# A change to a kernel

A Trainium2 kernel in raw Bass. Each change is traced through the code before it is run; then its result is given, and at the end why.

## The inputs

The reference program's inputs, by name, type and shape:

~~~text
x: float32 [4, 512, 512]
ctx_1024: float32 [4, 512, 256]
L0_xattn_Wq: float32 [128, 256]
L0_xattn_bq: float32 [128]
L0_xattn_Wk: float32 [128, 256]
L0_xattn_bk: float32 [128]
L0_ffn_ln1_w: float32 [512]
L0_ffn_ln2_w: float32 [512]
L0_ffn_wq: float32 [512, 2048]
L0_ffn_wk: float32 [512, 2048]
L0_ffn_wv: float32 [512, 2048]
L0_ffn_wo: float32 [2048, 512]
L0_ffn_gate_w: float32 [16, 512]
L0_ffn_eg_w: float32 [16, 352, 512]
L0_ffn_eu_w: float32 [16, 352, 512]
L0_ffn_ed_w: float32 [16, 512, 352]
L0_ffn_sg_w: float32 [704, 512]
L0_ffn_su_w: float32 [704, 512]
L0_ffn_sd_w: float32 [512, 704]
~~~

## The kernel

This version passes the check below. Parts that the changes do not touch are left out, as marked.

~~~python
from contextlib import ExitStack
import concourse.bass as bass
from concourse import mybir
F32 = mybir.dt.float32
F32R = mybir.dt.float32r
BF16 = mybir.dt.bfloat16
I32 = mybir.dt.int32
U32 = mybir.dt.uint32
ALU = mybir.AluOpType
ACT = mybir.ActivationFunctionType
AX = mybir.AxisListType
P = 128
NB = 4
S = 512
D = 512
DC = D // P
C = 256
CC = C // P
ST = S // P
T = NB * S
TT = T // P
H = 16
HD = 128
HP = H // 2
E = 16
TOPK = 6
I = 352
NSH = 2
NE = E + NSH
IT = [(0, 128), (128, 128), (256, 96)]
BT = 256
NBLOCKS = (T * TOPK + E * (BT - 1)) // BT // 2 * 2 + 2
SLOTS = NBLOCKS * BT
# ... lines 34 to 37 left out
ONE = 1
def matmul3(nc, out, lhs, rhs, start, stop):
    nc.tensor.matmul(out, lhs[0], rhs[0], start=start, stop=False)
    nc.tensor.matmul(out, lhs[0], rhs[1], start=False, stop=False)
    return nc.tensor.matmul(out, lhs[1], rhs[0], start=False, stop=stop)
# ... lines 43 to 48 left out
def constants(nc, sem, ident, ident16, causal, neg_half, eps):
    made = sem("const_made")
    with nc.Block() as block:
        @block.gpsimd
        def _(pool):
# ... lines 54 to 56 left out
            nc.gpsimd.memset(eps[:, 0, :], LN_EPS).then_inc(made, 1)
            nc.gpsimd.memset(eps[:, 1, :], RMS_EPS).then_inc(made, 1)
            pool.wait_ge(made, 5)
            nc.gpsimd.affine_select(out=ident[:], in_=ident[:], compare_op=ALU.not_equal, fill=1.0, base=0,
                                    pattern=[[-1, P]], channel_multiplier=1).then_inc(made, 1)
            nc.gpsimd.affine_select(out=causal[:], in_=causal[:], compare_op=ALU.is_ge, fill=MASKED, base=0,
# ... lines 63 to 76 stand in the diff
        xT = [sb(f"xT_{s}", [P, ST, S], F32R) for s in ("hi", "lo")]
        aT = [w[:, 0:ST * S].rearrange("p (j m) -> p j m", j=ST) for w in space]
        prob = sb("prob1", [P, ST, S])
        norm = sb("norm1", [P, ST, S])
# ... lines 81 to 88 left out
        rinv = sb("rinv1", [P, ST])
        ps_qk, ps_e = ps[0:2], ps[2:4] + ps[0:2]
# ... lines 91 to 97 stand in the diff
        pe_t, act_t, dve_t = sem("pe_t1"), sem("act_t1"), sem("dve_t1")
        pe_e, dve_max, act_exp = sem("pe_e1"), sem("dve_max1"), sem("act_exp1")
        dve_ri, act_nrm = sem("dve_ri1"), sem("act_nrm")
        pe_m, dve_x1 = sem("pe_m"), sem("dve_x1")
        pool_s1, act_hs, dve_h = sem("pool_s1"), sem("act_hs"), sem("dve_h1")
        x_tile = lambda n: 3 * ST * n - ST if n else 0
        h_tile = lambda n: 3 * ST * (n + 1) - (ST if n == NB - 1 else 0)
        a_tile = lambda n: 3 * ST * n + ST
        block = ctx.enter_context(nc.Block())
# ... lines 107 to 120 stand in the diff
                if n + 2 < NB:
                    sp.wait_ge(spilled[u], 16)
                    sp.wait_ge(act_hs, ST * (n + 1))
                    sp.dma_start(X[u][:], x[n + 2]).then_inc(ld_x[u], 16)
# ... lines 125 to 127 left out
        def _(pool):
            done = [0]
            def step(out, a, b, op):
                done[0] += 1
                nc.gpsimd.tensor_tensor(out, a, b, op).then_inc(pool_c, 1)
                pool.wait_ge(pool_c, done[0])
            def deviation(k, ready):
# ... lines 135 to 138 left out
                nc.gpsimd.tensor_tensor(shift[:, k, :], shift[:, k, :], rstd[:, k, :], ALU.mult).then_inc(ready, 1)
            def of_x(n):
                pool.wait_ge(dve_mv, ST * (n + 1))
                deviation(0, pool_x)
# ... lines 143 to 149 stand in the diff
                    low_feat(n + 1)
# ... lines 151 to 158 left out
        def _(pe):
            def transposed(src, i, k):
                if k >= ST:
                    pe.wait_ge(dve_t, k - ST + 1)
                for j in range(ST):
                    last = nc.tensor.transpose(ps_t[i][:, j * P:(j + 1) * P], src[:, i, j * P:(j + 1) * P], ident[:])
                last.then_inc(pe_t, 1)
            def normed_rows(n):
                for i in range(ST):
                    pe.wait_ge(dve_h, ST * n + i + 1)
# ... lines 169 to 176 stand in the diff
                        last = matmul3(nc, ps_qk[m][:], [w[:, m, c, :] for w in w_s], [f[:, c, :] for f in feat_s],
                                       c == 0, c == CC - 1)
                    last.then_inc(pe_qk, 1)
# ... lines 180 to 202 left out
        def _(act):
# ... lines 204 to 218 left out
            def normed_x1(n):
                act.wait_ge(pool_s1, n + 1)
                for i in range(ST):
                    nc.scalar.activation(HS[:, (ST * n + i) * D:(ST * n + i + 1) * D], X[n % 2][:, i, :], ACT.Identity,
                                         bias=shift[:, 1, i:i + 1], scale=rstd[:, 1, i:i + 1]).then_inc(act_hs, 1)
# ... lines 224 to 230 stand in the diff
            high_feat(0)
# ... lines 232 to 258 left out
        def _(dve):
# ... lines 260 to 270 left out
            def normed(n, i):
                row = slice((ST * n + i) * D, (ST * n + i + 1) * D)
                dve.wait_ge(act_hs, ST * n + i + 1)
                nc.vector.scalar_tensor_tensor(out=norm[:, i, :], in0=HS[:, row], scalar=rms[:, i:i + 1],
                                               in1=ln1b[:], op0=ALU.mult, op1=ALU.mult).then_inc(dve_h, 1)
            def low_of_rows(n):
                for i in range(ST):
                    w = slice((ST * n + i) * P, (ST * n + i + 1) * P)
                    low_of_tile(hT[1][:, :, w], hT[0][:, :, w], i, h_tile(n) + i)
            dve.wait_ge(ld_w, 16)
# ... lines 281 to 286 stand in the diff
                    dve.wait_ge(act_qk, 2 * n + m + 1)
                    nc.vector.scalar_tensor_tensor(out=qkT[1][:, m, :], in0=ps_qk[m][:], scalar=bias[:, m:m + 1],
                                                   in1=qkT[0][:, m, :].bitcast(F32), op0=ALU.add,
                                                   op1=ALU.subtract).then_inc(dve_qk, 1)
# ... lines 291 to 309 left out
                for i in range(ST):
# ... lines 311 to 313 left out
                    nc.vector.bn_stats(st6[:, 1, i, :], X[n % 2][:, i, :]).then_inc(dve_st1, 1)
# ... lines 315 to 317 left out
            dve.wait_ge(pool_x1, NB)
# ... lines 319 to 331 stand in the diff
        v_s = [sb(f"v_{s}", [P, TT, 2 * HD], F32R) for s in ("hi", "lo")]
        qkT = [sb(f"qkT_{s}", [P, 2, S], F32R) for s in ("hi", "lo")]
        prob = [sb(f"prob_{i}", [P, (i + 1) * P]) for i in range(ST)]
        pT = [w[:, 0:ST * S].rearrange("p (j t) -> p j t", j=ST) for w in space]
# ... lines 336 to 339 left out
        zero = sb("zero", [P, 1])
        ps_t, ps_p, ps_w = ps[2:4], ps[4:6], ps[6:8] + ps[2:4]
        ps_s = [ps_p[1], ps_p[0], ps[1], ps[0]]
        TILES = list(reversed(range(ST)))
        ps_o = ps_t[0]
# ... lines 345 to 351 stand in the diff
        pe_s, dve_max, act_exp = count("pe_s"), count("dve_max"), count("act_exp")
# ... lines 353 to 359 stand in the diff
        block = ctx.enter_context(nc.Block())
        @block.sync
# ... lines 362 to 393 stand in the diff
                    if job == 0:
                        pool.wait_ge(pe_qk, ONE + 2 * STEPS * g)
                    elif job == 1:
# ... lines 397 to 403 left out
        def _(pe):
            def project(hh, b, m, c):
                last = matmul3(nc, ps_p[m][:], [w[:, m, c, :] for w in wqk_s[hh]],
                               [h[:, c, b * S:(b + 1) * S] for h in hT], c == 0, c == DC - 1)
                if c == DC - 1:
                    last.then_inc(pe_qk, 1)
            def output(s, i, n):
# ... lines 411 to 423 stand in the diff
                    else:
                        pe.wait_ge(dve_v, ONE + VG * g + v - 1)
                    for k in range(2):
                        for c in range(DC):
                            last = matmul3(nc, ps_p[v % 2][:, k * 2 * HD:(k + 1) * 2 * HD],
# ... lines 429 to 431 left out
                for s in range(STEPS):
# ... lines 433 to 436 left out
                    for i in TILES:
# ... lines 438 to 440 left out
                                [k[:, 1, 0:width[i]] for k in qkT], True, False)
# ... lines 442 to 455 stand in the diff
                    for k, i in enumerate(TILES):
# ... lines 457 to 460 left out
                        for j in range(i + 1):
                            last = nc.tensor.transpose(ps_t[k % 2][:, j * P:(j + 1) * P], prob[i][:, j * P:(j + 1) * P], ident[:])
# ... lines 463 to 466 left out
                    for j in range(ST):
# ... lines 468 to 475 left out
                        last = nc.tensor.matmul(o, v_hi, p_lo, start=False, stop=j == ST - 1)
                    last.then_inc(pe_o, 1)
# ... lines 478 to 481 left out
        def _(act):
# ... lines 483 to 489 stand in the diff
                for v in range(VG):
                    act.wait_ge(pe_v, ONE + VG * g + v + 1)
                    nc.scalar.copy(v_s[0][:, 2 * v:2 * v + 2, :],
# ... lines 493 to 498 stand in the diff
                                             bias=negmax[:, s % 2, i:i + 1],
                                             accum_out=rsum[:, s % 2, i:i + 1]).then_inc(act_exp, 1)
                    high_qk(0, 2 * n + 3)
                    for k, i in enumerate(TILES):
# ... lines 503 to 509 left out
        def _(dve):
# ... lines 511 to 515 left out
            def add_output(s, n):
                dve.wait_ge(dve_ri, ONE + n)
                dve.wait_ge(dve_acc, ONE + ST * n)
                for i in range(ST):
                    tile = (s - 1) % NB * ST + i
                    dve.wait_ge(pe_w, ONE + ST * n + i + 1)
# ... lines 522 to 528 stand in the diff
                for v in range(VG):
                    dve.wait_ge(act_v, ONE + VG * g + v + 1)
                    nc.vector.tensor_tensor(v_s[1][:, 2 * v:2 * v + 2, :], ps_p[v % 2][:].rearrange("p (k n) -> p k n", k=2),
# ... lines 532 to 537 stand in the diff
                                                ALU.max, negate=True).then_inc(dve_max, 1)
# ... lines 539 to 552 left out
def normed_again(nc, sem, ps, ident, neg_half, eps, HS, hT, logits, rows, pad_rows, ln2, gateT, spill, space, wgu0):
    NG = TT // ST
    GU = 2 * DC * I
    PIECE = GU // NG
    with ExitStack() as ctx:
        sb = lambda name, shape, dt=F32: ctx.enter_context(nc.sbuf_tensor(name, shape, dt))
# ... lines 559 to 561 left out
        gate_s = [sb(f"gate_{s}", [P, DC, P], F32R) for s in ("hi", "lo")]
# ... lines 563 to 569 left out
        w_raw = sb("w_raw3", [P, GU])
        w_s = space
# ... lines 572 to 574 left out
        pool_z, act_g, dve_g, act_w, pool_w = sem("pool_z"), sem("act_g"), sem("dve_g"), sem("act_w3"), sem("pool_w3")
        dve_st, dve_mv, pool_c, pool_r = sem("dve_st3"), sem("dve_mv3"), sem("pool_c3"), sem("pool_r3")
        dve_h, pe_t, act_t, dve_t = sem("dve_h3"), sem("pe_t3"), sem("act_t3"), sem("dve_t3")
# ... lines 578 to 602 left out
            def step(out, a, b, op):
                done[0] += 1
                nc.gpsimd.tensor_tensor(out, a, b, op).then_inc(pool_c, 1)
                pool.wait_ge(pool_c, done[0])
# ... lines 607 to 710 left out
def shared_expert(nc, sem, ps, ident, HS, hT, logits, token_of, weight_of, expert_of, first_wgu,
# ... lines 712 to 714 left out
    JOBS, POOL_JOBS = 6, 3
    NI = len(IT)
    wgu = all_wgu[E:NE]
    with ExitStack() as ctx:
        sb = lambda name, shape, dt=F32: ctx.enter_context(nc.sbuf_tensor(name, shape, dt))
        raw = sb("wx_raw", [P, NI * D])
        wgu_s = [first_wgu, [sb(f"wgu_1{s}", [P, 2, DC, I], F32R) for s in ("hi", "lo")]]
        wdn_s = [sb(f"wdn_{s}", [P, NI, D], F32R) for s in ("hi", "lo")]
        hh = [[sb(f"hh_{k}{s}", [P, NI, S], F32R) for s in ("hi", "lo")] for k in range(2)]
        silu = sb("silu", [P, S])
        prod = sb("prod", [P, S])
# ... lines 726 to 731 left out
        before = sb("before", [P, P], BF16)
# ... lines 733 to 747 left out
        ps_g, ps_u, ps_d, ps_r, ps_c = ps[0:2], ps[2:4], ps[4:6], ps[6], ps[7]
        ld_w, pool_hi, pool_lo, pool_0 = sem("ld_w4"), sem("pool_hi4"), sem("pool_lo4"), sem("pool_04")
        pe_g, pe_u, act_s, dve_p, act_h, dve_h = (sem(k) for k in ("pe_g", "pe_u", "act_s", "dve_p", "act_h4", "dve_h4"))
        pe_d, dve_acc, stored = sem("pe_d"), sem("dve_acc4"), sem("stored")
        dve_r, dve_c, act_e, pe_r = sem("dve_r"), sem("dve_c"), sem("act_e"), sem("pe_r")
        pool_f, ld_f, scattered, ld_t, pe_tt, dve_tt = (sem(k) for k in ("pool_f", "ld_f4", "scattered", "ld_t", "pe_tt", "dve_tt"))
# ... lines 754 to 759 left out
            def load(src):
                sp.dma_start(raw[:, 0:src.shape[-1]], src).then_inc(ld_w, 16)
# ... lines 762 to 820 left out
            def down(n):
                if n == 0:
                    pe.wait_ge(pool_lo, 1)
                elif n == NBLK:
                    pe.wait_ge(dve_late, 1)
                pe.wait_ge(dve_h, NI * (n + 1))
                for i in range(ST):
                    if ST * n + i >= 2:
                        pe.wait_ge(dve_acc, ST * n + i - 1)
                    for c, (_, w) in enumerate(IT):
                        last = matmul3(nc, ps_d[i % 2][:], [h[0:w, c, i * P:(i + 1) * P] for h in hh[n % 2]],
                                       [x[0:w, c, :] for x in wdn_s], c == 0, c == NI - 1)
                    last.then_inc(pe_d, 1)
# ... lines 834 to 883 left out
            def step(ins):
                done[0] += 1
                ins.then_inc(dve_c, 1)
                dve.wait_ge(dve_c, done[0])
# ... lines 888 to 988 left out
def add_down(nc, dve, n, HS, ps_d, pe_d, dve_acc, NBLK):
    if n:
        dve.wait_ge(dve_acc, ST * n)
    for i in range(ST):
# ... lines 993 to 995 left out
        nc.vector.tensor_tensor(hs, ps_d[i % 2][:], hs, ALU.add).then_inc(dve_acc, 1)
def routed_experts(nc, sem, ps, ident, token_of, weight_of, expert_of, rows, first_wgu, wgu, wdn, out):
    NI = len(IT)
    HALVES = BT // P
# ... lines 1000 to 1005 stand in the diff
        counters, count = counting(sem)
        gu_raw = [sb(f"gu_raw{q}", [P, GU]) for q in range(2)]
        dn_raw = [sb(f"dn_raw{q}", [P, DN]) for q in range(2)]
        gu_s = [first_wgu, [sb(f"gu_1{s}", [P, 2, DC, I], F32R) for s in ("hi", "lo")]]
        dn_s = [[sb(f"dn_{q}{s}", [P, NI, D], F32R) for s in ("hi", "lo")] for q in range(2)]
        xg = [sb(f"xg{q}", [P, HALVES, D]) for q in range(2)]
        xT = [[sb(f"xT5_{q}{s}", [P, DC, BT], F32R) for s in ("hi", "lo")] for q in range(2)]
        hh = [[sb(f"hh5_{q}{s}", [P, NI, BT], F32R) for s in ("hi", "lo")] for q in range(2)]
        silu = [sb(f"silu5_{k}", [P, BT]) for k in range(2)]
        prod = [sb(f"prod5_{k}", [P, BT]) for k in range(2)]
        y = [sb(f"y{q}", [P, HALVES, D]) for q in range(2)]
        gidx = [[sb(f"gidx{q}{h}", [P, 1], U32) for h in range(HALVES)] for q in range(2)]
        sidx = [[sb(f"sidx{q}{h}", [P, 1], U32) for h in range(HALVES)] for q in range(2)]
        carry = sb("carry5", [P, 1])
        STARTS = 3
        begin = sb("begin", [P, STARTS])
        FIRST = 16 * STARTS
        SPLIT = ONE + PIECES
# ... lines 1024 to 1030 stand in the diff
        block = ctx.enter_context(nc.Block())
        def gu_piece(buf, k):
            return buf.rearrange("p m c i -> p (m c i)")[:, k * GU // GUP:(k + 1) * GU // GUP]
        @block.sync
        def _(sp):
            def expert(n):
# ... lines 1037 to 1050 stand in the diff
                for h in range(HALVES):
                    nc.gpsimd.indirect_dma_start(xg[q][:, h, :], None, rows, bass.IndirectOffsetOnAxis(ap=gidx[q][h][:], axis=0),
                                                 bounds_check=T + BT - 1, oob_is_err=True).then_inc(ld_x[q], 16)
            def scatter(q):
                for h in range(HALVES):
                    nc.gpsimd.indirect_dma_start(out, bass.IndirectOffsetOnAxis(ap=sidx[q][h][:], axis=0), y[q][:, h, :], None,
                                                 bounds_check=T + BT - 1, oob_is_err=True,
                                                 compute_op=ALU.add).then_inc(added, 16)
            def take_waits(done):
                pool.wait_ge(pool_c, ONE + done)
                nc.gpsimd.tensor_tensor(carry[:], ident[:, 0:1], ident[:, 0:1], ALU.add).then_inc(pool_c, 1)
# ... lines 1062 to 1077 stand in the diff
                    pool.wait_ge(pe_x, ONE + HALVES * (n + 1))
                    take_waits(2 * n)
                    gather(q)
                    pool.wait_ge(dve_y, ONE + HALVES * n)
# ... lines 1082 to 1094 stand in the diff
                for h in range(HALVES):
# ... lines 1096 to 1126 stand in the diff
                act.wait_ge(pe_x, ONE + HALVES * (n + 1) + h + 1)
                nc.scalar.copy(xT[q][0][:, :, h * P:(h + 1) * P], ps_t[h][:].rearrange("p (j t) -> p j t", j=DC)).then_inc(act_x, 1)
            def high_gu(q, k):
# ... lines 1130 to 1169 stand in the diff
                dve.wait_ge(act_x, ONE + HALVES * (n + 1) + h + 1)
                w = slice(h * P, (h + 1) * P)
                nc.vector.tensor_tensor(xT[q][1][:, :, w], ps_t[h][:].rearrange("p (j t) -> p j t", j=DC),
                                        xT[q][0][:, :, w].bitcast(F32), ALU.subtract).then_inc(dve_x, 1)
            def low_gu(q, k, done):
                dve.wait_ge(act_w, ONE + done)
                nc.vector.tensor_tensor(gu_piece(gu_s[q][1][:], k), gu_raw[q][:, k * GU // GUP:(k + 1) * GU // GUP],
                                        gu_piece(gu_s[q][0][:], k).bitcast(F32), ALU.subtract).then_inc(dve_w, 1)
            def low_dn(q, c, done):
                dve.wait_ge(act_w, ONE + done)
                nc.vector.tensor_tensor(dn_s[q][1][:, c, :], dn_raw[q][:, c * D:(c + 1) * D],
                                        dn_s[q][0][:, c, :].bitcast(F32), ALU.subtract).then_inc(dve_w, 1)
            for q in range(2):
                for h in range(HALVES):
# ... lines 1184 to 1237 stand in the diff
        sem = lambda name: ctx.enter_context(nc.semaphore(name))
        spill = nc.dram_tensor("x1_spill", [NB, P, ST, D], F32, kind="Internal").ap()
        rows = nc.dram_tensor("normed_rows", [T + BT, D], F32, kind="Internal").ap()
# ... lines 1241 to 1243 left out
        ident = sb("ident", [P, P])
        ident16 = sb("ident16", [P, P], BF16)
        causal = sb("causal", [P, P], BF16)
        neg_half = sb("neg_half", [P, ST])
        eps = sb("eps", [P, 2, ST])
        ps = [ctx.enter_context(nc.psum_tensor(f"ps{k}", [P, 512], F32)) for k in range(8)]
        constants(nc, sem, ident, ident16, causal, neg_half, eps)
        token_of = sb("token_of", [P, SLOTS // P + 8], U32)
        weight_of = sb("weight_of", [P, SLOTS // P + 2])
        expert_of = sb("expert_of", [1, NEXP], I32)
        space = [sb(f"space_{s}", [P, 2 * DC * I], F32R) for s in ("hi", "lo")]
        first_wgu = [w[:].rearrange("p (m c i) -> p m c i", m=2, c=DC) for w in space]
# ... lines 1256 to 1263 stand in the diff
            shared_expert(nc, sem, ps, ident, HS, hT, logits, token_of, weight_of, expert_of, first_wgu, wgu, wdn[E:NE],
                          table, tiled(out), pads(out))
        routed_experts(nc, sem, ps, ident, token_of, weight_of, expert_of, rows, first_wgu, wgu, wdn, out)
# ... lines 1267 to 1274 left out
    down = np.concatenate([w("ed_w").transpose(0, 2, 1), w("sd_w").T.reshape(NSH, I, D)])
    down = np.concatenate([down, np.zeros((NE, len(IT) * P - I, D), np.float32)], axis=1)
# ... lines 1277 to 1300 left out
~~~

## The check

Each version is built for the chip and then run in the instruction-level simulator with its race detector on. The run must end, and the outputs must be finite and agree with the reference within bounds. A version can fail by a data race, a semaphore race, a deadlock, NaN or inf, wrong values, a read of memory that it has not written, or a refusal by the build. The simulator fills memory that was never written with NaN and refuses most reads of bytes that still belong to an earlier tile.

## Change 1, to the kernel above

~~~diff
--- before.py
+++ after.py
@@ -63,14 +63,15 @@
                                     pattern=[[-1, P]], channel_multiplier=1).then_inc(made, 1)
             pool.wait_ge(made, 7)
             nc.gpsimd.tensor_copy(ident16[:], ident[:]).then_inc(made, 1)
-def cross_attention(nc, sem, ps, ident, neg_half, eps, HS, hT, space, x, ctxT, wqkT, bqk, ln1, spill):
+def cross_attention(nc, sem, ps, ident, neg_half, eps, HS, hT, space, x, ctxT, wqkT, bqk, ln1, spill,
+                    next_raw, next_w, ld_next):
     with ExitStack() as ctx:
         sb = lambda name, shape, dt=F32: ctx.enter_context(nc.sbuf_tensor(name, shape, dt))
         X = [sb(f"x_{u}", [P, ST, S]) for u in range(2)]
         feat = [sb(f"feat_{u}", [P, CC, S]) for u in range(2)]
         feat_s = [sb(f"feat_{s}", [P, CC, S], F32R) for s in ("hi", "lo")]
         w_raw = sb("wqk_raw", [P, 2, CC, P])
-        w_s = [sb(f"wqk1_{s}", [P, 2, CC, P], F32R) for s in ("hi", "lo")]
+        w_s = [w[:, ST * S:ST * S + 2 * CC * P].rearrange("p (m c n) -> p m c n", m=2, c=CC) for w in space]
         bias = sb("bqk", [P, 2])
         ln1b = sb("ln1b", [P, D])
         qkT = [sb(f"qkT1_{s}", [P, 2, S], F32R) for s in ("hi", "lo")]
@@ -91,7 +92,8 @@
         ps_t = ps_m = ps[4:8]
         ld_w, ld_b, ld_x, ld_f = sem("ld_w"), sem("ld_b"), [sem(f"ld_x{u}") for u in range(2)], [sem(f"ld_f{u}") for u in range(2)]
         spilled = [sem(f"spilled{u}") for u in range(2)]
-        act_w, dve_w, act_f, pool_f = sem("act_w1"), sem("dve_w1"), sem("act_f"), sem("pool_f1")
+        act_w, dve_w = sem("act_w1"), sem("dve_w1")
+        act_f, dve_f, pool_f = sem("act_f"), sem("dve_f1"), sem("pool_f1")
         pe_qk, act_qk, dve_qk = sem("pe_qk1"), sem("act_qk1"), sem("dve_qk1")
         dve_st, dve_mv, pool_x, act_xn = sem("dve_st"), sem("dve_mv"), sem("pool_x"), sem("act_xn")
         dve_st1, dve_mv1, pool_x1, pool_c = sem("dve_st1"), sem("dve_mv1"), sem("pool_x1"), sem("pool_c1")
@@ -107,14 +109,19 @@
         @block.sync
         def _(sp):
             sp.dma_start(w_raw[:], wqkT).then_inc(ld_w, 16)
-            sp.dma_start(feat[0][:], ctxT[0]).then_inc(ld_f[0], 16)
+            sp.dma_start(X[0][:], x[0]).then_inc(ld_x[0], 16)
             sp.dma_start(ln1b[:], ln1.partition_broadcast(P)).then_inc(ld_b, 16)
             sp.dma_start(feat[1][:], ctxT[1]).then_inc(ld_f[1], 16)
             sp.dma_start(X[1][:], x[1]).then_inc(ld_x[1], 16)
+            for raw, src, landed in zip(next_raw, next_w, ld_next):
+                sp.dma_start(raw[:], src).then_inc(landed, 16)
             for n in range(NB):
                 u = n % 2
                 if n + 2 < NB:
-                    sp.wait_ge(pool_f, n + 1)
+                    if n:
+                        sp.wait_ge(pool_f, n)
+                    else:
+                        sp.wait_ge(dve_f, 1)
                     sp.dma_start(feat[u][:], ctxT[n + 2]).then_inc(ld_f[u], 16)
                 sp.wait_ge(dve_x1, ST * (n + 1))
                 sp.dma_start(spill[n], X[u][:]).then_inc(spilled[u], 16)
@@ -143,7 +150,6 @@
             def low_feat(n):
                 pool.wait_ge(act_f, n + 1)
                 nc.gpsimd.tensor_tensor(feat_s[1][:], feat[n % 2][:], feat_s[0][:].bitcast(F32), ALU.subtract).then_inc(pool_f, 1)
-            low_feat(0)
             of_x(0)
             for n in range(NB):
                 if n + 1 < NB:
@@ -169,8 +175,10 @@
                     transposed(norm, i, h_tile(n) + i)
             pe.wait_ge(dve_w, 1)
             for n in range(NB):
-                pe.wait_ge(pool_f, n + 1)
-                if n:
+                if n == 0:
+                    pe.wait_ge(dve_f, 1)
+                else:
+                    pe.wait_ge(pool_f, n)
                     pe.wait_ge(act_exp, ST * n)
                 for m in range(2):
                     for c in range(CC):
@@ -224,7 +232,7 @@
             def normed_rows(n):
                 for i in range(ST):
                     high_of_tile(hT[0][:, :, (ST * n + i) * P:(ST * n + i + 1) * P], i, h_tile(n) + i)
-            act.dma_start(X[0][:], x[0]).then_inc(ld_x[0], 16)
+            act.dma_start(feat[0][:], ctxT[0]).then_inc(ld_f[0], 16)
             act.dma_start(bias[:], bqk).then_inc(ld_b, 16)
             act.wait_ge(ld_w, 16)
             nc.scalar.copy(w_s[0][:], w_raw[:]).then_inc(act_w, 1)
@@ -281,6 +289,8 @@
             dve.wait_ge(act_w, 1)
             nc.vector.tensor_tensor(w_s[1][:], w_raw[:], w_s[0][:].bitcast(F32), ALU.subtract).then_inc(dve_w, 1)
             statistics(0)
+            dve.wait_ge(act_f, 1)
+            nc.vector.tensor_tensor(feat_s[1][:], feat[0][:], feat_s[0][:].bitcast(F32), ALU.subtract).then_inc(dve_f, 1)
             dve.wait_ge(ld_b, 32)
             for n in range(NB):
                 for m in range(2):
@@ -319,13 +329,12 @@
             for i in range(ST):
                 normed(NB - 1, i)
             low_of_rows(NB - 1)
-def self_attention(nc, sem, ps, ident, ident16, causal, HS, hT, space, wqk, wv, wo):
+def self_attention(nc, sem, ps, ident, ident16, causal, HS, hT, space, raw, ld_raw, wqk, wv, wo):
     STEPS = 2 * NB
     VG = TT // 2
     with ExitStack() as ctx:
         sb = lambda name, shape, dt=F32: ctx.enter_context(nc.sbuf_tensor(name, shape, dt))
         counters, count = counting(sem)
-        raw = [sb(f"w_raw{r}", [P, 1024]) for r in range(2)]
         wqk_s = [[sb(f"wqk_{hh}{s}", [P, 2, DC, HD], F32R) for s in ("hi", "lo")] for hh in range(2)]
         wv_s = [sb(f"wv_{s}", [P, DC, 2 * HD], F32R) for s in ("hi", "lo")]
         wo_s = [sb(f"wo_{s}", [P, 2, D], F32R) for s in ("hi", "lo")]
@@ -345,7 +354,7 @@
         SCALE = float(HD) ** -0.5
         width = [max(2, i + 1) * P for i in range(ST)]
         first = [0, P, 2 * P, 2 * P]
-        ld_raw = [sem(f"ld_raw{r}") for r in range(2)]
+        act_first, dve_first = sem("act_first"), sem("dve_first")
         pool_hi, pool_lo, pool_0 = count("pool_hi"), count("pool_lo"), sem("pool_0")
         pe_qk, act_qk, dve_qk = count("pe_qk"), count("act_qk"), count("dve_qk")
         pe_v, act_v, dve_v = count("pe_v"), count("act_v"), count("dve_v")
@@ -353,7 +362,7 @@
         pe_t, act_t, dve_t = count("pe_t"), count("act_t"), count("dve_t")
         pe_o, act_o, dve_o = count("pe_o"), count("act_o"), count("dve_o")
         dve_ri, pe_w, dve_acc = count("dve_ri"), count("pe_w"), count("dve_acc")
-        JOBS, EARLY = 4, 2
+        JOBS, EARLY = 4, 1
         flat_qk = [[w[:].rearrange("p a c n -> p (a c n)") for w in wqk_s[hh]] for hh in range(2)]
         flat_v = [w[:].rearrange("p c n -> p (c n)") for w in wv_s]
         flat_o = [w[:].rearrange("p a n -> p (a n)") for w in wo_s]
@@ -362,32 +371,29 @@
         def _(sp):
             def load(r, src):
                 sp.dma_start(raw[r][:], src.rearrange("a p n -> p (a n)")).then_inc(ld_raw[r], 16)
-            load(0, wqk[0:1])
-            load(1, wv[0:1])
+            sp.wait_ge(dve_first, 1)
             with sp.Fori(0, HP) as g:
                 for job in range(JOBS):
                     src = [wqk[bass.ds(2 * g + 1, 1)], wo[bass.ds(g, 1)], wqk[bass.ds(2 * g + 2, 1)], wv[bass.ds(g + 1, 1)]][job]
-                    sp.wait_ge(pool_lo, ONE + JOBS * g + job + 1)
+                    sp.wait_ge(pool_lo, ONE + JOBS * g + job)
                     load(job % 2, src)
         @block.gpsimd
         def _(pool):
             for counter in counters:
                 nc.gpsimd.sem_inc(counter, ONE)
+            def split(r, dst, done):
+                nc.gpsimd.tensor_tensor(dst[0], raw[r][:], zero[:].to_broadcast([P, 1024]), ALU.add).then_inc(pool_hi, 1)
+                pool.wait_ge(pool_hi, ONE + done + 1)
+                nc.gpsimd.tensor_tensor(dst[1], raw[r][:], dst[0].bitcast(F32), ALU.subtract).then_inc(pool_lo, 1)
+            nc.gpsimd.memset(zero[:], 0.0).then_inc(pool_0, 1)
+            pool.wait_ge(pool_0, 1)
+            pool.wait_ge(ld_raw[1], 16)
+            split(1, flat_v, 0)
             for buf in oT + wo_s:
                 nc.gpsimd.memset(buf[:].bitcast(F32), 0.0).then_inc(pool_0, 1)
             for buf in pT:
                 nc.gpsimd.memset(buf[:].bitcast(F32), 0.0).then_inc(pool_0, 1)
             nc.gpsimd.memset(rinv[:], 0.0).then_inc(pool_0, 1)
-            nc.gpsimd.memset(zero[:], 0.0).then_inc(pool_0, 1)
-            pool.wait_ge(pool_0, 8)
-            def split(r, dst, done):
-                nc.gpsimd.tensor_tensor(dst[0], raw[r][:], zero[:].to_broadcast([P, 1024]), ALU.add).then_inc(pool_hi, 1)
-                pool.wait_ge(pool_hi, ONE + done + 1)
-                nc.gpsimd.tensor_tensor(dst[1], raw[r][:], dst[0].bitcast(F32), ALU.subtract).then_inc(pool_lo, 1)
-            pool.wait_ge(ld_raw[0], 16)
-            split(0, flat_qk[0], 0)
-            pool.wait_ge(ld_raw[1], 16)
-            split(1, flat_v, 1)
             with pool.Fori(0, HP) as g:
                 for job in range(JOBS):
                     pool.wait_ge(ld_raw[job % 2], 32 * g + 16 * (job // 2) + 32)
@@ -411,13 +417,13 @@
                 hh = (s - 1) % STEPS // NB
                 matmul3(nc, ps_w[i][:], [o[:, i * P:(i + 1) * P] for o in oT], [w[:, hh, :] for w in wo_s],
                         True, True).then_inc(pe_w, 1)
-            pe.wait_ge(pool_0, 8)
-            pe.wait_ge(pool_lo, ONE + 1)
+            pe.wait_ge(pool_0, 1)
+            pe.wait_ge(dve_first, 1)
             for m in range(2):
                 for c in range(DC):
                     project(0, 0, m, c)
             with pe.Fori(0, HP) as g:
-                pe.wait_ge(pool_lo, ONE + JOBS * g + 2)
+                pe.wait_ge(pool_lo, ONE + JOBS * g + EARLY)
                 for v in range(VG):
                     if v < 2:
                         pe.wait_ge(dve_qk, ONE + 2 * STEPS * g + v + 1)
@@ -442,14 +448,16 @@
                         nc.tensor.matmul(ps_s[i][:, i * P:(i + 1) * P], ident16[:], causal[:],
                                          start=False, stop=True).then_inc(pe_s, 1)
                     pe.wait_ge(dve_o, ONE + n)
-                    if s == 1:
-                        pe.wait_ge(pool_lo, ONE + JOBS * g + 4)
+                    if s == 0:
+                        pe.wait_ge(pool_0, 8)
+                    elif s == 1:
+                        pe.wait_ge(pool_lo, ONE + JOBS * g + EARLY + 2)
                     for i in range(ST):
                         output(s, i, n)
                     if s + 1 == NB:
-                        pe.wait_ge(pool_lo, ONE + JOBS * g + 3)
+                        pe.wait_ge(pool_lo, ONE + JOBS * g + EARLY + 1)
                     elif s + 1 == STEPS:
-                        pe.wait_ge(pool_lo, ONE + JOBS * g + 5)
+                        pe.wait_ge(pool_lo, ONE + JOBS * g + EARLY + 3)
                     pe.wait_ge(act_exp, ONE + ST * n + ST)
                     for c in range(DC):
                         project(*nxt, 0, c)
@@ -483,7 +491,9 @@
             def high_qk(m, done):
                 act.wait_ge(pe_qk, ONE + done)
                 nc.scalar.mul(qkT[0][:, m, :], ps_p[m][:], SCALE if m == 0 else 1.0).then_inc(act_qk, 1)
-            act.wait_ge(pool_0, 8)
+            act.wait_ge(pool_0, 1)
+            act.wait_ge(ld_raw[0], 16)
+            nc.scalar.copy(flat_qk[0][0], raw[0][:]).then_inc(act_first, 1)
             high_qk(0, 1)
             high_qk(1, 2)
             with act.Fori(0, HP) as g:
@@ -493,6 +503,8 @@
                                    ps_p[v % 2][:].rearrange("p (k n) -> p k n", k=2)).then_inc(act_v, 1)
                 for s in range(STEPS):
                     n = STEPS * g + s
+                    if s == 0:
+                        act.wait_ge(pool_0, 8)
                     for k, i in enumerate(TILES):
                         act.wait_ge(dve_max, ONE + ST * n + k + 1)
                         nc.scalar.activation(prob[i][:], ps_s[i][:, 0:(i + 1) * P], ACT.Exp,
@@ -522,7 +534,10 @@
                     hs = HS[:, tile * D:(tile + 1) * D]
                     nc.vector.scalar_tensor_tensor(out=hs, in0=ps_w[i][:], scalar=rinv[:, (s - 1) % 2, i:i + 1],
                                                    in1=hs, op0=ALU.mult, op1=ALU.add).then_inc(dve_acc, 1)
-            dve.wait_ge(pool_0, 8)
+            dve.wait_ge(pool_0, 1)
+            dve.wait_ge(ld_raw[0], 16)
+            dve.wait_ge(act_first, 1)
+            nc.vector.tensor_tensor(flat_qk[0][1], raw[0][:], flat_qk[0][0].bitcast(F32), ALU.subtract).then_inc(dve_first, 1)
             low_qk(0, 1)
             low_qk(1, 2)
             with dve.Fori(0, HP) as g:
@@ -532,6 +547,8 @@
                                             v_s[0][:, 2 * v:2 * v + 2, :].bitcast(F32), ALU.subtract).then_inc(dve_v, 1)
                 for s in range(STEPS):
                     n = STEPS * g + s
+                    if s == 0:
+                        dve.wait_ge(pool_0, 8)
                     for k, i in enumerate(TILES):
                         dve.wait_ge(pe_s, ONE + ST * n + k + 1)
                         nc.vector.tensor_reduce(negmax[:, s % 2, i:i + 1], ps_s[i][:, 0:(i + 1) * P], AX.X,
@@ -1000,6 +1017,7 @@
     GU, DN = 2 * DC * I, NI * D
     GUP, DNP = 4, NI
     PIECES = GUP + DNP
+    TURNS = NBLOCKS // 2 - 1
     assert HALVES == 2 and NBLOCKS % 2 == 0
     with ExitStack() as ctx:
         sb = lambda name, shape, dt=F32: ctx.enter_context(nc.sbuf_tensor(name, shape, dt))
@@ -1024,7 +1042,7 @@
         ps_g, ps_u, ps_t, ps_d = ps[0:2], ps[2:4], ps[4:6], ps[6:8]
         ld_gu, ld_dn, ld_x = ([sem(f"{k}{q}") for q in range(2)] for k in ("ld_gu", "ld_dn", "ld_xg"))
         added, pool_c = sem("added"), count("pool_c5")
-        pool_0 = sem("pool_05")
+        pool_0, dve_0 = sem("pool_05"), sem("dve_05")
         act_w, dve_w, act_x, dve_x, pe_x = (count(k) for k in ("act_w5", "dve_w5", "act_x", "dve_x", "pe_x"))
         pe_g, pe_u, act_s, dve_p, act_h, dve_h = (count(k) for k in ("pe_g5", "pe_u5", "act_s5", "dve_p5", "act_h5", "dve_h5"))
         pe_d, dve_y, dve_i = count("pe_d5"), count("dve_y"), count("dve_i")
@@ -1037,14 +1055,17 @@
                 return sp.value_load(expert_of[0:1, n], min_val=0, max_val=E - 1)
             def load(buf, src, e, landed):
                 sp.dma_start(buf[:], src[bass.ds(e, 1)].rearrange("a p n -> p (a n)")).then_inc(landed, 16)
-            with sp.Fori(0, NBLOCKS // 2) as g:
+            def step(g, q, more=True):
+                n = 2 * g + q
+                this = expert(bass.ds(n, 1))
+                sp.wait_ge(dve_w, SPLIT + PIECES * (n - 1))
+                load(dn_raw[q], wdn, this, ld_dn[q])
+                if more:
+                    load(gu_raw[1 - q], wgu, expert(bass.ds(n + 1, 1)), ld_gu[1 - q])
+            with sp.Fori(0, TURNS) as g:
                 for q in range(2):
-                    n = 2 * g + q
-                    this, following = expert(bass.ds(n, 1)), expert(bass.ds(n + 1, 1))
-                    sp.wait_ge(dve_w, SPLIT + PIECES * (n - 1))
-                    load(dn_raw[q], wdn, this, ld_dn[q])
-                    load(gu_raw[1 - q], wgu, following, ld_gu[1 - q])
-            sp.wait_ge(ld_gu[0], 16 * (NBLOCKS // 2))
+                    step(g, q)
+            step(TURNS, 0, False)
         @block.gpsimd
         def _(pool):
             def gather(q):
@@ -1062,16 +1083,16 @@
             for counter in counters:
                 nc.gpsimd.sem_inc(counter, ONE)
             nc.gpsimd.sem_inc(dve_w, PIECES)
-            for buf in [y[0], carry] + [b for b in dn_s[1] + hh[1]]:
-                nc.gpsimd.memset(buf[:].bitcast(F32), 0.0).then_inc(pool_0, 1)
-            pool.wait_ge(pool_0, 6)
             pool.wait_ge(dve_i, ONE + 1)
+            gather(0)
+            gather(1)
             for k in range(STARTS):
                 nc.gpsimd.dma_start(begin[:, k:k + 1], ident[:, 0:1]).then_inc(added, 16)
+            for buf in [y[0], carry]:
+                nc.gpsimd.memset(buf[:], 0.0).then_inc(pool_0, 1)
+            pool.wait_ge(pool_0, 2)
             pool.wait_ge(added, FIRST)
-            gather(0)
-            gather(1)
-            with pool.Fori(0, NBLOCKS // 2) as g:
+            with pool.Fori(0, TURNS) as g:
                 for q in range(2):
                     n = 2 * g + q
                     pool.wait_ge(dve_i, ONE + n + 2)
@@ -1082,13 +1103,13 @@
                     pool.wait_ge(added, FIRST + 16 * HALVES * n)
                     take_waits(2 * n + 1)
                     scatter(q)
-            pool.wait_ge(dve_i, ONE + NBLOCKS + 2)
-            pool.wait_ge(dve_y, ONE + HALVES * NBLOCKS)
-            pool.wait_ge(added, FIRST + 16 * HALVES * NBLOCKS)
-            scatter(0)
-            pool.wait_ge(added, FIRST + 16 * HALVES * (NBLOCKS + 1))
-            for q in range(2):
-                pool.wait_ge(ld_x[q], 16 * HALVES * (NBLOCKS // 2 + 1))
+            for n in range(2 * TURNS, 2 * TURNS + 3):
+                pool.wait_ge(dve_i, ONE + n + 2)
+                pool.wait_ge(dve_y, ONE + HALVES * n)
+                pool.wait_ge(added, FIRST + 16 * HALVES * n)
+                scatter(n % 2)
+            pool.wait_ge(added, FIRST + 16 * HALVES * (2 * TURNS + 3))
+            pool.wait_ge(ld_x[1], 16 * HALVES * (TURNS + 1))
         @block.tensor
         def _(pe):
             def transposed(q):
@@ -1096,31 +1117,39 @@
                     for j in range(DC):
                         last = nc.tensor.transpose(ps_t[h][:, j * P:(j + 1) * P], xg[q][:, h, j * P:(j + 1) * P], ident[:])
                     last.then_inc(pe_x, 1)
-            pe.wait_ge(pool_0, 6)
             pe.wait_ge(ld_x[0], 16 * HALVES)
             transposed(0)
-            with pe.Fori(0, NBLOCKS // 2) as g:
-                for q in range(2):
-                    n = 2 * g + q
-                    pe.wait_ge(dve_x, ONE + HALVES * (n + 1))
-                    pe.wait_ge(dve_w, SPLIT + PIECES * n)
-                    for c, (i0, w) in enumerate(IT):
-                        k = (NI * q + c) % 2
-                        pe.wait_ge(dve_p, ONE + NI * n + max(c - 1, 0))
-                        for m, bank in enumerate((ps_g[k], ps_u[k])):
-                            for j in range(DC):
-                                last = matmul3(nc, bank[0:w, 0:BT], [x[:, m, j, i0:i0 + w] for x in gu_s[q]],
-                                               [x[:, j, :] for x in xT[q]], j == 0, j == DC - 1)
-                            last.then_inc((pe_g, pe_u)[m], 1)
+            pe.wait_ge(dve_0, 4)
+            def down(n, q):
+                pe.wait_ge(dve_h, ONE + NI * n)
+                pe.wait_ge(dve_y, ONE + HALVES * n)
+                for h in range(HALVES):
+                    for c, (_, w) in enumerate(IT):
+                        last = matmul3(nc, ps_d[h][:], [x[0:w, c, h * P:(h + 1) * P] for x in hh[1 - q]],
+                                       [x[0:w, c, :] for x in dn_s[1 - q]], c == 0, c == NI - 1)
+                    last.then_inc(pe_d, 1)
+            def step(g, q, more=True):
+                n = 2 * g + q
+                pe.wait_ge(dve_x, ONE + HALVES * (n + 1))
+                pe.wait_ge(dve_w, SPLIT + PIECES * n)
+                for c, (i0, w) in enumerate(IT):
+                    k = (NI * q + c) % 2
+                    pe.wait_ge(dve_p, ONE + NI * n + max(c - 1, 0))
+                    for m, bank in enumerate((ps_g[k], ps_u[k])):
+                        for j in range(DC):
+                            last = matmul3(nc, bank[0:w, 0:BT], [x[:, m, j, i0:i0 + w] for x in gu_s[q]],
+                                           [x[:, j, :] for x in xT[q]], j == 0, j == DC - 1)
+                        last.then_inc((pe_g, pe_u)[m], 1)
+                if more:
                     pe.wait_ge(ld_x[1 - q], 16 * HALVES * (g + 1 + q))
                     transposed(1 - q)
-                    pe.wait_ge(dve_h, ONE + NI * n)
-                    pe.wait_ge(dve_y, ONE + HALVES * n)
-                    for h in range(HALVES):
-                        for c, (_, w) in enumerate(IT):
-                            last = matmul3(nc, ps_d[h][:], [x[0:w, c, h * P:(h + 1) * P] for x in hh[1 - q]],
-                                           [x[0:w, c, :] for x in dn_s[1 - q]], c == 0, c == NI - 1)
-                        last.then_inc(pe_d, 1)
+                down(n, q)
+            with pe.Fori(0, TURNS) as g:
+                for q in range(2):
+                    step(g, q)
+            step(TURNS, 0, False)
+            pe.wait_ge(dve_w, SPLIT + PIECES * 2 * TURNS + DNP)
+            down(2 * TURNS + 1, 1)
         @block.scalar
         def _(act):
             def high_rows(q, n, h):
@@ -1130,40 +1159,49 @@
                 nc.scalar.copy(gu_piece(gu_s[q][0][:], k), gu_raw[q][:, k * GU // GUP:(k + 1) * GU // GUP]).then_inc(act_w, 1)
             def high_dn(q, c):
                 nc.scalar.copy(dn_s[q][0][:, c, :], dn_raw[q][:, c * D:(c + 1) * D]).then_inc(act_w, 1)
-            act.wait_ge(pool_0, 6)
             for h in range(HALVES):
                 high_rows(0, -1, h)
-            with act.Fori(0, NBLOCKS // 2) as g:
-                for q in range(2):
-                    n = 2 * g + q
-                    def gated(c):
-                        k, w = (NI * q + c) % 2, IT[c][1]
-                        act.wait_ge(pe_g, ONE + NI * n + c + 1)
-                        act.wait_ge(dve_p, ONE + NI * n + max(c - 1, 0))
-                        nc.scalar.activation(silu[k][0:w, :], ps_g[k][0:w, 0:BT], ACT.Silu).then_inc(act_s, 1)
-                    def high_product(c):
-                        k, w = (NI * q + c) % 2, IT[c][1]
-                        act.wait_ge(dve_p, ONE + NI * n + c + 1)
-                        nc.scalar.copy(hh[q][0][0:w, c, :], prod[k][0:w, :]).then_inc(act_h, 1)
-                    act.wait_ge(ld_dn[q], 16 * (g + 1))
-                    act.wait_ge(pe_d, ONE + HALVES * n)
-                    high_dn(q, 0)
-                    high_dn(q, 1)
+            act.wait_ge(dve_0, 4)
+            def step(g, q, more=True):
+                n = 2 * g + q
+                def gated(c):
+                    k, w = (NI * q + c) % 2, IT[c][1]
+                    act.wait_ge(pe_g, ONE + NI * n + c + 1)
+                    act.wait_ge(dve_p, ONE + NI * n + max(c - 1, 0))
+                    nc.scalar.activation(silu[k][0:w, :], ps_g[k][0:w, 0:BT], ACT.Silu).then_inc(act_s, 1)
+                def high_product(c):
+                    k, w = (NI * q + c) % 2, IT[c][1]
+                    act.wait_ge(dve_p, ONE + NI * n + c + 1)
+                    nc.scalar.copy(hh[q][0][0:w, c, :], prod[k][0:w, :]).then_inc(act_h, 1)
+                def ahead(k):
+                    if more:
+                        high_gu(1 - q, k)
+                act.wait_ge(ld_dn[q], 16 * (g + 1))
+                act.wait_ge(pe_d, ONE + HALVES * n)
+                high_dn(q, 0)
+                high_dn(q, 1)
+                if more:
                     act.wait_ge(ld_gu[1 - q], 16 * (g + 1))
                     act.wait_ge(pe_u, ONE + NI * n)
-                    high_gu(1 - q, 0)
-                    gated(0)
-                    high_dn(q, 2)
-                    high_product(0)
-                    high_gu(1 - q, 1)
-                    gated(1)
-                    high_gu(1 - q, 2)
-                    high_product(1)
-                    gated(2)
+                ahead(0)
+                gated(0)
+                high_dn(q, 2)
+                high_product(0)
+                ahead(1)
+                gated(1)
+                ahead(2)
+                high_product(1)
+                gated(2)
+                if more:
                     high_rows(1 - q, n, 0)
-                    high_product(2)
+                high_product(2)
+                if more:
                     high_rows(1 - q, n, 1)
-                    high_gu(1 - q, 3)
+                ahead(3)
+            with act.Fori(0, TURNS) as g:
+                for q in range(2):
+                    step(g, q)
+            step(TURNS, 0, False)
         @block.vector
         def _(dve):
             def low_rows(q, n, h):
@@ -1184,54 +1222,70 @@
                     at = HALVES * (q + 2) + h
                     last = nc.vector.tensor_copy(gidx[q][h][:], token_of[:, at:at + 1])
             last.then_inc(dve_i, 1)
-            dve.wait_ge(pool_0, 6)
+            for buf in dn_s[1] + hh[1]:
+                nc.vector.memset(buf[:].bitcast(F32), 0.0).then_inc(dve_0, 1)
+            dve.wait_ge(pool_0, 2)
             for h in range(HALVES):
                 low_rows(0, -1, h)
-            with dve.Fori(0, NBLOCKS // 2) as g:
-                for q in range(2):
-                    n = 2 * g + q
-                    split = PIECES * n
-                    def product(c):
-                        k, w = (NI * q + c) % 2, IT[c][1]
-                        dve.wait_ge(act_s, ONE + NI * n + c + 1)
-                        dve.wait_ge(pe_u, ONE + NI * n + c + 1)
-                        dve.wait_ge(dve_h, ONE + NI * n + max(c - 1, 0))
-                        nc.vector.tensor_tensor(prod[k][0:w, :], ps_u[k][0:w, 0:BT], silu[k][0:w, :], ALU.mult).then_inc(dve_p, 1)
-                    def low_product(c):
-                        k, w = (NI * q + c) % 2, IT[c][1]
-                        dve.wait_ge(act_h, ONE + NI * n + c + 1)
-                        nc.vector.tensor_tensor(hh[q][1][0:w, c, :], prod[k][0:w, :], hh[q][0][0:w, c, :].bitcast(F32),
-                                                ALU.subtract).then_inc(dve_h, 1)
-                    dve.wait_ge(added, FIRST + 16 * HALVES * (n - 1))
-                    for h in range(HALVES):
-                        nc.vector.tensor_copy(sidx[q][h][:], token_of[:, bass.ds(HALVES * n + h, 1)])
+            def add_indices(n, q):
+                dve.wait_ge(added, FIRST + 16 * HALVES * (n - 1))
+                for h in range(HALVES):
+                    last = nc.vector.tensor_copy(sidx[q][h][:], token_of[:, bass.ds(HALVES * n + h, 1)])
+                return last
+            def weigh(n, q):
+                dve.wait_ge(added, FIRST + 16 * HALVES * n)
+                for h in range(HALVES):
+                    dve.wait_ge(pe_d, ONE + HALVES * n + h + 1)
+                    nc.vector.tensor_scalar(y[1 - q][:, h, :], ps_d[h][:], weight_of[:, bass.ds(HALVES * n + h, 1)], None,
+                                            ALU.mult).then_inc(dve_y, 1)
+            def step(g, q, more=True):
+                n = 2 * g + q
+                split = PIECES * n
+                def product(c):
+                    k, w = (NI * q + c) % 2, IT[c][1]
+                    dve.wait_ge(act_s, ONE + NI * n + c + 1)
+                    dve.wait_ge(pe_u, ONE + NI * n + c + 1)
+                    dve.wait_ge(dve_h, ONE + NI * n + max(c - 1, 0))
+                    nc.vector.tensor_tensor(prod[k][0:w, :], ps_u[k][0:w, 0:BT], silu[k][0:w, :], ALU.mult).then_inc(dve_p, 1)
+                def low_product(c):
+                    k, w = (NI * q + c) % 2, IT[c][1]
+                    dve.wait_ge(act_h, ONE + NI * n + c + 1)
+                    nc.vector.tensor_tensor(hh[q][1][0:w, c, :], prod[k][0:w, :], hh[q][0][0:w, c, :].bitcast(F32),
+                                            ALU.subtract).then_inc(dve_h, 1)
+                def ahead(k, done):
+                    if more:
+                        low_gu(1 - q, k, split + done)
+                last = add_indices(n, q)
+                if more:
                     for h in range(HALVES):
                         last = nc.vector.tensor_copy(gidx[q][h][:], token_of[:, bass.ds(HALVES * (n + 4) + h, 1)])
-                    last.then_inc(dve_i, 1)
-                    low_dn(q, 0, split + 1)
-                    low_dn(q, 1, split + 2)
-                    low_gu(1 - q, 0, split + 3)
-                    product(0)
-                    low_dn(q, 2, split + 4)
-                    low_product(0)
-                    low_gu(1 - q, 1, split + 5)
-                    product(1)
-                    low_gu(1 - q, 2, split + 6)
-                    low_product(1)
-                    product(2)
+                last.then_inc(dve_i, 1)
+                low_dn(q, 0, split + 1)
+                low_dn(q, 1, split + 2)
+                ahead(0, 3)
+                product(0)
+                low_dn(q, 2, split + (4 if more else 3))
+                low_product(0)
+                ahead(1, 5)
+                product(1)
+                ahead(2, 6)
+                low_product(1)
+                product(2)
+                if more:
                     low_rows(1 - q, n, 0)
-                    low_product(2)
+                low_product(2)
+                if more:
                     low_rows(1 - q, n, 1)
-                    low_gu(1 - q, 3, split + 7)
-                    dve.wait_ge(added, FIRST + 16 * HALVES * n)
-                    for h in range(HALVES):
-                        dve.wait_ge(pe_d, ONE + HALVES * n + h + 1)
-                        nc.vector.tensor_scalar(y[1 - q][:, h, :], ps_d[h][:], weight_of[:, bass.ds(HALVES * n + h, 1)], None,
-                                                ALU.mult).then_inc(dve_y, 1)
-            dve.wait_ge(added, FIRST + 16 * HALVES * NBLOCKS)
-            for h in range(HALVES):
-                last = nc.vector.tensor_copy(sidx[0][h][:], token_of[:, HALVES * NBLOCKS + h:HALVES * NBLOCKS + h + 1])
-            last.then_inc(dve_i, 1)
+                ahead(3, 7)
+                weigh(n, q)
+            with dve.Fori(0, TURNS) as g:
+                for q in range(2):
+                    step(g, q)
+            step(TURNS, 0, False)
+            n = 2 * TURNS + 1
+            add_indices(n, 1).then_inc(dve_i, 1)
+            weigh(n, 1)
+            add_indices(n + 1, 0).then_inc(dve_i, 1)
 def program(nc, x, ctxT, wqkT, bqk, ln1, ln2, wqk, wv, wo, gateT, wgu, wdn, out):
     with ExitStack() as ctx:
         sb = lambda name, shape, dt=F32: ctx.enter_context(nc.sbuf_tensor(name, shape, dt))
@@ -1256,8 +1310,12 @@
         with ExitStack() as stream:
             HS = stream.enter_context(nc.sbuf_tensor("HS", [P, TT * D], F32))
             hT = [stream.enter_context(nc.sbuf_tensor(f"hT_{s}", [P, DC, T], F32R)) for s in ("hi", "lo")]
-            cross_attention(nc, sem, ps, ident, neg_half, eps, HS, hT, space, x, ctxT, wqkT, bqk, ln1, spill)
-            self_attention(nc, sem, ps, ident, ident16, causal, HS, hT, space, wqk, wv, wo)
+            with ExitStack() as weights:
+                raw = [weights.enter_context(nc.sbuf_tensor(f"w_raw{r}", [P, 1024], F32)) for r in range(2)]
+                ld_raw = [sem(f"ld_raw{r}") for r in range(2)]
+                cross_attention(nc, sem, ps, ident, neg_half, eps, HS, hT, space, x, ctxT, wqkT, bqk, ln1, spill,
+                                raw, (wqk[0], wv[0]), ld_raw)
+                self_attention(nc, sem, ps, ident, ident16, causal, HS, hT, space, raw, ld_raw, wqk, wv, wo)
             logits = stream.enter_context(nc.sbuf_tensor("logits", [P, TT, E], F32))
             normed_again(nc, sem, ps, ident, neg_half, eps, HS, hT, logits, tiled(rows), pads(rows), ln2, gateT, spill,
                          space, wgu[E])
~~~

### Trace

1. Hunks in order.
- `cross_attention`: new arguments; `w_s` becomes a view of `space`; `dve_f` added; X[0] and feat[0] swap queues; `next_raw` is loaded; the low part of feat 0 moves from Pool to DVE; PE and SP count `pool_f` one lower.
- `self_attention`: `raw`/`ld_raw` come from outside; the first wqk split goes to ACT/DVE (`act_first`, `dve_first`); `EARLY` 2→1; `pool_0` waits split into 1 and 8.
- `routed_experts`: `TURNS`, a peeled last step, gathers ahead of the `begin` DMAs, memsets moved to DVE (`dve_0`), `pool_0` 6→2.
- `program`: raw buffers in a `weights` stack.

2. Is `w_s` in bounds and apart from aT? `space` holds 2·4·352 = 2816 elements. aT takes 0:2048 and `w_s` takes 2048:2560. Disjoint and inside.

3. Does SBUF still fit? In bytes: space 22528, HS 32768, hT 65536, X 16384, feat 8192, feat_s 8192, w_raw 2048, ln1b 2048, qkT 8192, xT 16384, prob 8192, norm 8192, raw 8192: 206848. Printed constants (ident 512, ident16 256, causal 256, token_of 544, weight_of 520, small ones) bring about 209300. The usable figure is about 212992. Lines 81 to 88 are left out, so the total cannot be closed exactly; the printed names suggest small statistics, and net growth is 8192 − 4096.

4. Feat counts. DVE waits `act_f` 1, then increments `dve_f`. PE n=0 waits `dve_f` 1; n=1 waits `pool_f` 1, Pool's first increment, from `low_feat(1)`; n=3 waits 3. SP before overwriting feat[0] (n=0) waits `dve_f` 1, which follows ACT's read through `act_f`; n=1 waits `pool_f` 1. X[0] still gives `ld_x[0]` 16 and feat[0] `ld_f[0]` 16; `ld_b` still totals 32. `statistics(0)` needs only X[0], so no cycle appears.

5. Raw preloads. `wqk[0]` and `wv[0]` each land in a [P, 1024] buffer, 16 per `ld_raw`. Readers: ACT and DVE wait `ld_raw[0]` 16, Pool waits `ld_raw[1]` 16. SP reloads raw[0] after `dve_first`, itself after `act_first`. Reload of raw[1] (g=0, job 1) waits `pool_lo` ONE+1, the v split. Job 2 waits ONE+2, job 0's split of raw[0]. At g=7, job 0 waits ONE+28: 1 early split plus 27 jobs, through job 2 of g=6. Correct.

6. PE's `pool_lo` waits: v needs +1 at g=0; job 0 makes +2 (EARLY+1, at s+1==NB); job 1 makes +3 (EARLY+2, s==1); job 2 makes +4 (EARLY+3). All match their weights.

7. Zeroing: zero 1, oT+wo_s 4, pT 2, rinv 1 = 8. Could zeros be read early? PE `output` at s=0, ACT at s=0 and DVE at s=0 each wait for 8 first. Pool's job 1 overwrite of wo_s is behind a wait whose line is left out. Counters are raised by Pool before its zero memset, so `pool_0` ≥ 1 orders them ahead of PE's first increments.

8. Routed lengths. NBLOCKS = 16368//256 = 63, //2·2 = 62, +2 = 64; TURNS = 31. Loop steps are 0..61, the peeled step is 62. The worst case is 63 blocks, 0..62, so dropping block 63 loses nothing. Column 2·64+1 = 129 of token_of's 136, and 127 of weight_of's 130, are inside.

9. Peeled counts. `dve_i` is ONE+64 after step 62, then 65 and 66; Pool wants ONE+n+2 for n = 62, 63, 64. `dve_y` reaches ONE+128 after `weigh(63)`, wanted at n=64. `added` ends at FIRST+32·65, matching 2·TURNS+3. `dve_w` gains only 3 in step 62; PE waits SPLIT+434+3. `low_dn(q, 2)` waits split+3, ACT's third copy when no gu piece runs. `down(63, 1)` reads hh[0] and dn_s[0], written at step 62. `ld_x[1]` gets 32 gathers, 32·32 = the final wait. `ld_gu[0]`'s last load (n=61) is awaited by ACT at step 61. No hang.

10. The removed `pool_0` 6. PE waits `ld_x[0]` 32, after Pool's counter increments. ACT's first wait is `pe_x`, after PE. The four zeroed tiles are read by `down(0, 0)` after `dve_0` 4; ACT's later writes follow it through `pe_d`, and DVE's through `act_w`. y[0] is zeroed before Pool's `pool_0` 2, hence before scatter 0.

11. The gathers moved ahead of `begin`. gidx is ready at `dve_i` ONE+1. DVE overwrites gidx[0] at step 0 only after `low_rows(0, -1)`, behind `ld_x[0]`, so that is covered.

12. What else hung on the old order? Before: `pool.wait_ge(added, FIRST)`, then `gather(0)`. DVE's step 0 came after gather → PE → ACT → `low_rows`, so all three `begin` DMAs had landed and `added` was 48 when `add_indices(0)` waited for 48+32·(−1) = 16. Now the gathers precede the three `begin` DMAs, each +16 on `added`. The DVE chain passes `ld_x[0]` (gathers only) and `pool_0` 2, whose memsets are issued after the `begin` DMAs but do not wait for them. Pool's wait for FIRST raises nothing that DVE reads before step 0.

13. So DVE waits for 16 while three DMAs adding 16 each may be in flight. Any one, or parts of several, can meet it. The Trainium skill's page "DMA: Bandwidth & Descriptors" says DMAs through one engine are not ordered on completion and warns about in-flight DMAs sharing a semaphore. Does data depend on it? sidx[0] has no earlier reader, so values stay right. From step 1 the threshold is 48, unambiguous: scatter n is issued only after FIRST+32n.

14. Weighing. Arithmetic, counts and lifetimes close. The one fault is the wait for 16 on `added` at step 0, now unordered with the three `begin` increments; it fits a semaphore race by static order, though harmless to values and possibly accepted if increments of one queue are taken as ordered. The forecast is a semaphore race, with a pass as the close alternative.

Verdict before the run: it fails with a semaphore race (chance of passing: 45 in 100).

### Result

The version failed with a semaphore race.

~~~text
SemaphoreRace: DVE (I-7075) waits for semaphore $220 added >= 16, which can be met by Pool (I-6000) (incremented it to 16) and also by Pool (I-6002) (incremented it to 48): on hardware the wait may pass after either.
~~~

## Trying a fix

Steps 12 and 13 found it: semaphore $220 is `added`, DVE's I-7075 is the step 0 wait in `add_indices`, and Pool's I-6000 and I-6002 are the first and third `begin` DMAs, reaching 16 and 48. DVE needs all three increments ordered before that wait.

~~~diff
--- before.py
+++ after.py
@@ -1228,4 +1228,5 @@
             for h in range(HALVES):
                 low_rows(0, -1, h)
+            dve.wait_ge(added, FIRST)
             def add_indices(n, q):
                 dve.wait_ge(added, FIRST + 16 * HALVES * (n - 1))
~~~

A wait for `FIRST`, 48, counts all three increments, so the step 0 wait for 16 follows them all. No scatter can add to `added` before it, since scatter 0 needs `dve_i` ONE + 2 from DVE's step 0. Pool issues the `begin` DMAs without needing DVE's later work, so no cycle arises. No space or count changes. The remaining risk is a second fault hidden among the many moved waits. Chance of passing: 88 in 100.

The patched version passed the check.

The run confirms that a wait for `FIRST` on DVE, placed after `low_rows` and before the loop, leaves no race that the check reports; the patched version was not run on a chip. It cures the fault. It gives up the overlap of the `begin` DMAs with the part of DVE's step 0 that stands before the wait for `FIRST` in `weigh`, while the early gathers and the moved memsets stay. Pool's own wait for `FIRST` could instead have gone above its memsets, ahead of `pool_0` ≥ 2.

## Why change 1 failed

For a wait for at least a count, an increment that it did not count is safe if it is ordered after the wait or after the increments that the wait counted. The wait for 16 can be met by one `begin` DMA, and the other two are ordered after neither. Before the change DVE's loop lay behind Pool's wait for `FIRST` through `gather(0)`, `ld_x[0]`, `pe_x` and `act_x`.

On a chip early passage is real, since the DMA page warns about in-flight DMAs sharing a semaphore. But the wait guards only `sidx[0]`, which has no earlier reader, and `weigh` waits for FIRST itself. By the code, only the checker objects (not run on a chip).

The trace in hindsight. Steps 12 and 13 decided it. Recounted and holding: 206848 bytes in step 3, ONE+28 in step 5, the total of 8 in step 7, NBLOCKS 64 and TURNS 31 in step 8, 65 scatters and SPLIT+434+3 in step 9.

Step 3 rested on left-out lines for the small buffers, and step 7 on a left-out wait before the `wo_s` overwrite; the patched version, which keeps both, settles them for the check. Step 14's doubt, whether increments from one queue count as ordered, is settled by the message: they do not. The trace named no second fault, and the run of the patched version showed none.

To carry over. When DMAs that raise a shared semaphore are moved later than the work that used to wait for all of them, check every other engine's wait on that semaphore whose threshold is below their full total. Each increment that such a wait does not count must be ordered after the wait or after the increments that it counts. Where neither holds, order the wait after all of the increments, as the patch does.
